# A change to a kernel

A Trainium2 kernel in raw Bass. Each change is traced through the code before it is run; then its result is given, and at the end why.

## The inputs

From the reference program:

~~~python
kernel_name = 'mk_flamingo_gated_d1_seqx_r4_5f485a'
~~~

The reference program's inputs, by name, type and shape:

~~~text
x: float32 [4, 512, 1024]
ctx_4096: float32 [4, 64, 1024]
g_xattn: float32 [1]
g_ffn: float32 [1]
L0_xattn_Wq: float32 [4096, 1024]
L0_xattn_Wk: float32 [1024, 1024]
L0_xattn_Wv: float32 [1024, 1024]
L0_xattn_Wd: float32 [1024, 4096]
L0_ffn_w_gate: float32 [512, 1024]
L0_ffn_s_wgate: float32 [512]
L0_ffn_w_up: float32 [512, 1024]
L0_ffn_s_wup: float32 [512]
L0_ffn_w_down: float32 [1024, 512]
L0_ffn_s_wdown: float32 [1024]
L0_ffn_inv_gate: float32 [1024]
L0_ffn_inv_up: float32 [1024]
L0_ffn_inv_inter: float32 [512]
~~~

## The kernel

This version passes the check below. Parts that the changes do not touch are left out, as marked.

~~~python
from contextlib import ExitStack
import numpy as np
import concourse.bass as bass
from concourse import mybir
F32 = mybir.dt.float32
F32R = mybir.dt.float32r
BF16 = mybir.dt.bfloat16
ACT = mybir.ActivationFunctionType
ALU = mybir.AluOpType
AX_X = mybir.AxisListType.X
P = 128
BATCH, SEQ, DIM = 4, 512, 1024
HEADS, KV_HEADS, HD, KEYS = 32, 8, 128, 64
FFN = 512
HALVES = 2
EC = DIM // P
FC = FFN // P
HTOK = BATCH * SEQ // HALVES
HTILES = HTOK // P
TILES = HALVES * HTILES
PTILES = SEQ // P
HKEYS = BATCH * KEYS // HALVES
PAIRS = HEADS // 2
GROUPS = KV_HEADS
HB = BATCH // HALVES
BT = SEQ // P
UPG = 2 * HB
UNITS = GROUPS * UPG
OPG = HB * 2 * BT
VPG = 8
WDS = 3
CH = 512
# ... lines 33 to 40 stand in the diff
QMAX = 127.0
LIMIT = 10.0
MASKED = -3.0e38
# ... lines 44 to 63 left out
def gated_block(nc, x, ctx_t, g_att, g_ffn, wq_t, wk_t, wv_t, wd_t, wg_t, wu_t, wo_t,
                s_gate, s_up, s_down, inv_gate, inv_up, inv_inter, consts, out):
    kv_dram = nc.dram_tensor("kv_scratch", (HALVES * GROUPS, P, 3, HKEYS), F32, kind="Internal").ap()
    x1_dram = nc.dram_tensor("x1_scratch", (TILES, P, DIM), F32, kind="Internal").ap()
    root = ExitStack()
    with root:
        def sem(name):
            return root.enter_context(nc.semaphore(name))
        def sb(stack, name, shape, dt):
            return stack.enter_context(nc.sbuf_tensor(name, [P] + shape, dt))
# ... lines 74 to 98 left out
        with ExitStack() as s:
# ... lines 100 to 110 left out
            wq_hi = sb(s, "wq_hi", [2, EC * 256], F32R)
# ... lines 112 to 114 left out
            wd_hi = sb(s, "wd_hi", [WDS, CH], F32R)
            with ExitStack() as over:
                wd_raw = sb(over, "wd_raw", [WDS, CH], F32)
            wd_lo = sb(s, "wd_lo", [WDS, CH], F32R)
            rot = sb(s, "rot", [2, 2, CH], F32)
            red = sb(s, "red", [3, 2 * BT], F32)
            xn = sb(s, "xn", [DIM], F32)
# ... lines 122 to 130 stand in the diff
            ib = sb(s, "ib", [2, FFN], BF16)
            qi = sb(s, "qi", [2, FC, P], BF16)
            xi = sb(s, "xi", [2, FFN], F32)
            sb(s, "gap_a", [TO_XT - FAR], F32)
            xa = sb(s, "xa", [2, DIM], F32)
# ... lines 136 to 146 stand in the diff
            v_sd = sb(s, "v_sd", [DIM], F32)
# ... lines 148 to 154 stand in the diff
        eps_set, gate_done = sem("eps_set"), sem("gate_done")
        ctx_hi_done = sem("ctx_hi_done")
        ctx_lo_done = [sem("ctx_lo_done0"), sem("ctx_lo_done1")]
# ... lines 158 to 164 left out
        norm2_done = sem("norm2_done")
        xt_ps, xt_hi_done, xt_lo_done = sem("xt_ps"), sem("xt_hi_done"), sem("xt_lo_done")
        wq_in = [sem(f"wq_in{k}") for k in range(2)]
        wd_in = [sem(f"wd_in{k}") for k in range(WDS)]
# ... lines 169 to 171 left out
        qa_done, q_done = sem("qa_done"), sem("q_done")
        ropea_done, ropeb_done, rope_done = sem("ropea_done"), sem("ropeb_done"), sem("rope_done")
        s_done, mask_done, max_done, sub_done, exp_done = sem("s_done"), sem("mask_done"), sem("max_done"), sem("sub_done"), sem("exp_done")
        sum_done, rcp_done, share_done, p_done = sem("sum_done"), sem("rcp_done"), sem("share_done"), sem("p_done")
        pt_ps, pt_hi_done, pt_lo_done = sem("pt_ps"), sem("pt_hi_done"), sem("pt_lo_done")
        vw_ps, vw_hi_done, vw_lo_done = sem("vw_ps"), sem("vw_hi_done"), sem("vw_lo_done")
# ... lines 178 to 184 stand in the diff
        amax_done, imax_done = sem("amax_done"), sem("imax_done")
        scale_done, inv_done, rg_done, ru_done = sem("scale_done"), sem("inv_done"), sem("rg_done"), sem("ru_done")
        tg_ps, tu_ps, qg_done, qu_done = sem("tg_ps"), sem("tu_ps"), sem("qg_done"), sem("qu_done")
# ... lines 188 to 193 left out
        Q_BANK, S_BANK, T_BANK, O_BANK, V_BANK = 0, 2, 3, 4, 6
# ... lines 195 to 208 left out
            if t < 3:
                return rot[:, t - 1, :, :].rearrange("p a n -> p (a n)")
            return far[:, 2 * (t - 3), :]
# ... lines 212 to 218 stand in the diff
            def load_ctx(c):
                rows = slice(c * EC // 2, (c + 1) * EC // 2)
                sp.dma_start(ctx[:, rows, :], ctx_t[:, rows, :]).then_inc(ctx_in[c], 16)
            load_ctx(0)
            for b in range(KVB):
# ... lines 224 to 232 left out
                if b == 1:
                    sp.dma_start(gates[:, 0:1], g_att.partition_broadcast(P)).then_inc(gate_in, 16)
                    sp.dma_start(gates[:, 1:2], g_ffn.partition_broadcast(P)).then_inc(gate_in, 16)
                sp.dma_start(acc[:, b, :], x[b, :, :]).then_inc(x_in[b], 16)
            def load_wq(pair):
                dst = wq_raw[:, pair % 2, :].rearrange("p (c j h d) -> p c j h d", j=2, h=2, d=64)
                src = wq_t[pair % PAIRS, :, :].rearrange("p (c h j d) -> p c h j d", h=2, j=2, d=64)
                for h in range(2):
                    for j in range(2):
                        sp.dma_start(dst[:, :, j, h, :], src[:, :, h, j, :]).then_inc(wq_in[pair % 2], 16)
            def load_wd(v):
                g, n, p, hd = (v // VPG) % GROUPS, (v % VPG) // 4, (v // 2) % 2, v % 2
                k = 2 * n + hd
                sp.dma_start(wd_raw[:, v % WDS, :], wd_t[2 * g + p, :, k * CH:(k + 1) * CH]).then_inc(wd_in[v % WDS], 16)
# ... lines 247 to 249 left out
            def store(part, src):
                for h in range(HALVES):
                    sp.dma_start(kv_dram[h * GROUPS:(h + 1) * GROUPS, :, part, :].rearrange("g p k -> p g k"),
                                 src[:, :, h * HKEYS:(h + 1) * HKEYS]).then_inc(kv_store, 16)
# ... lines 254 to 264 left out
            def load_k(gg):
                for r in range(2):
                    for j in range(2):
                        src = kv_dram[gg, j * 64:(j + 1) * 64, 0, :].rearrange("p (b k) -> p b k", b=HB)
                        dst = kblk[r * 64:(r + 1) * 64, j, 1:3, :] if r else kblk[0:64, j, 0:4:3, :]
                        sp.dma_start(dst, src).then_inc(k_in, 16)
# ... lines 271 to 278 left out
            def next_values(gg):
                if gg < HALVES * GROUPS:
                    sp.wait_ge(vw_ps, VPG * gg)
                    load_v(gg)
            def store_rows(half, t):
                sp.wait_ge(o_done, (half * GROUPS + GROUPS - 1) * OPG + (t // BT) * 2 * BT + BT + t % BT + 1)
                sp.dma_start(x1_dram[half * HTILES + t, :, :], acc[:, t, :]).then_inc(x1_store[t], 16)
            load_k(0)
            load_v(0)
            for half in range(HALVES):
                for u in range(UNITS):
                    unit, gg = half * UNITS + u, half * GROUPS + u // UPG
                    if u % 2 == 0 and unit // 2 + 1 < HALVES * PAIRS:
                        if unit >= 2:
                            sp.wait_ge(q_done, unit)
# ... lines 294 to 310 left out
                    if u == 3 and half == 1:
                        for t in range(HTILES):
                            sp.wait_ge(x1_store[t], 16)
                            sp.wait_ge(part_done, TILES + t + 1)
                            sp.dma_start(acc[:, t, :], x[HTILES + t, :, :]).then_inc(x_in[t], 16)
                if half == 0:
                    sp.wait_ge(part_done, TILES)
# ... lines 318 to 320 left out
                    sp.wait_ge(s_done, UNITS)
# ... lines 322 to 324 left out
                    next_values(GROUPS)
                    sp.wait_ge(xt_ps, HTILES + 1)
                    sp.dma_start(xn[:, :], x[TILES - 1, :, :]).then_inc(xl_in[HTILES - 1], 16)
                    sp.wait_ge(o_ps, GROUPS * OPG - 2 * BT)
                    for t in range(3, HTILES - 1):
                        sp.dma_start(rows_of(1, t), x[HTILES + t, :, :]).then_inc(xl_in[t], 16)
                    for t in range(HTILES):
# ... lines 332 to 345 stand in the diff
                sp.wait_ge(x1_store[n % HTILES], 16 * (n // HTILES + 1))
                sp.dma_start(xa[:, n % 2, :], x1_dram[n, :, :]).then_inc(xa_in[n % 2], 16)
            def load_sum(n):
                if there(n - 2):
                    sp.wait_ge(sum2_done, n - 1)
                sp.dma_start(xb[:, n % 2, :], x1_dram[n, :, :]).then_inc(xb_in[n % 2], 16)
# ... lines 352 to 363 stand in the diff
            for k in range(4):
                sp.wait_ge(out_store[k], 16 * (TILES // 4))
        @block.tensor
        def _(pe):
            def three(dst, a_hi, a_lo, b_hi, b_lo, start, stop):
                pe.matmul(dst, a_hi, b_hi, start=start, stop=False)
                pe.matmul(dst, a_hi, b_lo, start=False, stop=False)
# ... lines 371 to 398 left out
            def turn_rows(half, t):
# ... lines 400 to 402 left out
                if half == 1 and t == 0:
                    pe.wait_ge(ropeb_done, UNITS)
                if half == 1 and t == BT:
                    pe.wait_ge(o_done, GROUPS * OPG)
                if half == 1 and t == BT + 1:
                    pe.wait_ge(vw_lo_done, 2 * GROUPS * VPG)
# ... lines 409 to 411 left out
            def queries(unit, part):
                half, b, pair, slot = unit // UNITS, unit % 2, unit // 2, (unit // 2) % 2
                j, c = part // 4, part % 4
                if j == 0 and c == 0:
                    if unit % UNITS < 2:
                        pe.wait_ge(xt_lo_done, half * HTILES + (b + 1) * BT)
# ... lines 418 to 428 left out
                if c == 3:
                    ins.then_inc(q_done if j else qa_done, 1)
            def score(unit):
# ... lines 432 to 442 left out
            def turn_probs(unit):
                pe.wait_ge(p_done, unit + 1)
                if unit:
                    pe.wait_ge(pt_lo_done, unit)
                for t in range(BT):
                    ins = pe.transpose(p_turned[:, t * P:(t + 1) * P], prob[:, 2 * t:2 * t + 2, :].rearrange("p a b -> p (a b)"), ident)
                ins.then_inc(pt_ps, 1)
            def values(gg, i):
                v, hd = gg * VPG + i, i % 2
                if i == 0:
                    pe.wait_ge(v_in, 32 * (gg + 1))
                pe.wait_ge(wd_lo_done, v + 1)
                if v >= 2:
                    pe.wait_ge(vw_lo_done, 2 * (v - 1))
                keys = slice(hd * KEYS, hd * KEYS + HKEYS)
                three(bank(V_BANK + i % 2), v_t[:, 0, keys], v_t[:, 1, keys], wd_hi[:, v % WDS, :], wd_lo[:, v % WDS, :],
                      True, True).then_inc(vw_ps, 1)
            def outputs(gg, c):
# ... lines 461 to 467 left out
                cols, dst = slice(n * CH, (n + 1) * CH), bank(O_BANK + c % 2)
# ... lines 469 to 474 left out
            def slot(half, u):
# ... lines 476 to 548 left out
                if kind == 3:
# ... lines 550 to 557 left out
                    if filled:
                        outputs(gg - 1, 15)
                    turn_probs(unit - 2)
                    queries(unit, 3)
                    score(unit - 1)
                    queries(unit, 4)
                    values(gg, 4)
                    queries(unit, 5)
# ... lines 566 to 603 stand in the diff
                pe.wait_ge(qg_done, n + 1)
                if there(n - 1):
                    pe.wait_ge(go_done, n)
                for ec in range(EC):
                    ins = pe.matmul(bank(4), qg[:, n % 2, ec, :], wg[:, ec, :], start=(ec == 0), stop=(ec == EC - 1))
                ins.then_inc(g_ps, 1)
            def up(n):
                if n == 0:
                    pe.wait_ge(fw_in[1], 16)
# ... lines 613 to 618 left out
            def down(n):
                if n == 0:
                    pe.wait_ge(fw_in[2], 16)
# ... lines 622 to 627 left out
            def turn_gate(n):
                pe.wait_ge(rg_done, n + 1)
                for ec in range(EC):
                    ins = pe.transpose(bank(0, 2)[:, ec * P:(ec + 1) * P], xg[:, n % 2, ec * P:(ec + 1) * P], ident)
                ins.then_inc(tg_ps, 1)
            def turn_up(n):
                pe.wait_ge(ru_done, n + 1)
                for ec in range(EC):
                    ins = pe.transpose(bank(2, 2)[:, ec * P:(ec + 1) * P], xu[:, n % 2, ec * P:(ec + 1) * P], ident)
                ins.then_inc(tu_ps, 1)
            def turn_inter(n):
                pe.wait_ge(ri_done, n + 1)
                if there(n - 1):
                    pe.wait_ge(r_done, n)
# ... lines 642 to 648 stand in the diff
                    gate(s - 1)
                    up(s - 1)
                if there(s):
                    turn_gate(s)
                if there(s - 2):
                    turn_inter(s - 2)
                if there(s):
                    turn_up(s)
        @block.scalar
        def _(act):
            def split_ctx(c):
                rows = slice(c * EC // 2, (c + 1) * EC // 2)
                act.wait_ge(ctx_in[c], 16)
                act.activation(ctx_hi[:, rows, :], ctx[:, rows, :], ACT.Copy).then_inc(ctx_hi_done, 1)
# ... lines 663 to 669 left out
            def split_wq(pair, k):
                cols = slice(k * CH, (k + 1) * CH)
                act.wait_ge(wq_in[pair % 2], 64 * (pair // 2 + 1))
                act.activation(wq_hi[:, pair % 2, cols], wq_raw[:, pair % 2, cols], ACT.Copy).then_inc(wq_hi_done, 1)
            def split_wd(v):
                if v < HALVES * GROUPS * VPG:
                    act.wait_ge(wd_in[v % WDS], 16 * (v // WDS + 1))
                    act.activation(wd_hi[:, v % WDS, :], wd_raw[:, v % WDS, :], ACT.Copy).then_inc(wd_hi_done, 1)
# ... lines 678 to 690 left out
            def root(n, half):
                act.wait_ge(stat_done, HTILES * n)
                act.activation(newton[:, 0, :], mv[:, half * HTILES:(half + 1) * HTILES, 1], ACT.Sqrt, bias=eps[:, 0:1]).then_inc(root_done, 1)
            root(1, 0)
            act.wait_ge(gate_in, 32)
            act.activation(gates[:, :], gates[:, :], ACT.Tanh).then_inc(gate_done, 1)
            def copy_rows(half, t):
                act.wait_ge(xt_ps, half * HTILES + t + 1)
                act.activation(xt_hi[:, :, t * P:(t + 1) * P],
                               turn_banks(half, t).rearrange("p (c n) -> p c n", c=EC), ACT.Copy).then_inc(xt_hi_done, 1)
            def copy_probs(unit):
                p, b, gg = (unit // HB) % 2, unit % HB, unit // UPG
                act.wait_ge(pt_ps, unit + 1)
                if gg >= 1:
                    act.wait_ge(o_ps, (gg - 1) * OPG + (b + 1) * 2 * BT)
                act.activation(pt_hi[:, p, b, :], p_turned, ACT.Copy).then_inc(pt_hi_done, 1)
            def copy_values(gg, i):
                n, p, hd = i // 4, (i // 2) % 2, i % 2
                act.wait_ge(vw_ps, gg * VPG + i + 1)
                if gg >= 1:
                    act.wait_ge(o_ps, (gg - 1) * OPG + (3 + n) * BT)
                cols = slice(n * CH, (n + 1) * CH)
                for bl in range(HB):
                    rows = slice(64 * ((hd + bl) % 2), 64 * ((hd + bl) % 2) + 64)
                    act.activation(vw_hi[rows, p, bl, cols], bank(V_BANK + i % 2)[rows, :], ACT.Copy).then_inc(vw_hi_done, 1)
            def exponential(unit):
                act.wait_ge(sub_done, unit + 1)
                act.activation(prob[:, :, :], prob[:, :, :], ACT.Exp, scale=SCALE).then_inc(exp_done, 1)
# ... lines 719 to 721 left out
            def slot(half, u):
# ... lines 723 to 754 left out
                if kind == 3:
# ... lines 756 to 761 left out
                    copy_probs(unit - 2)
                    next_wq(unit, 3)
                    split_wd(VPG * gg + 6)
                    exponential(unit - 1)
                    copy_values(gg, 4)
                    copy_values(gg, 5)
                if half == 0 and u == UNITS - 2:
# ... lines 769 to 797 stand in the diff
                    act.wait_ge(xg_done, n - 1)
                    act.wait_ge(xu_done, n - 1)
                if n == HTILES:
                    act.wait_ge(norm2_done, 2)
                act.activation(yb[:, n % 2, :], xa[:, n % 2, :], ACT.Identity, scale=rstd2[:, n:n + 1],
                               bias=shift2[:, n:n + 1]).then_inc(y_done, 1)
            def evacuate_gate(n):
                act.wait_ge(tg_ps, n + 1)
                act.activation(qg[:, n % 2, :, :].rearrange("p c n -> p (c n)"), bank(0, 2), ACT.Copy, bias=-MAGIC).then_inc(qg_done, 1)
            def evacuate_up(n):
                act.wait_ge(tu_ps, n + 1)
                act.activation(qu[:, n % 2, :, :].rearrange("p c n -> p (c n)"), bank(2, 2), ACT.Copy, bias=-MAGIC).then_inc(qu_done, 1)
# ... lines 810 to 812 left out
            def round_rows(n):
                act.wait_ge(inv_done, n + 1)
                act.activation(xg[:, n % 2, :], xg[:, n % 2, :], ACT.Copy, scale=sc[:, n % 2, 4:5], bias=MAGIC).then_inc(rg_done, 1)
                act.activation(xu[:, n % 2, :], xu[:, n % 2, :], ACT.Copy, scale=sc[:, n % 2, 5:6], bias=MAGIC).then_inc(ru_done, 1)
            def round_inter(n):
                act.wait_ge(iinv_done, n + 1)
                act.activation(xi[:, n % 2, :], xi[:, n % 2, :], ACT.Copy, scale=sc[:, n % 2, 7:8], bias=MAGIC).then_inc(ri_done, 1)
            def silu(n):
                act.wait_ge(go_done, n + 1)
# ... lines 822 to 830 stand in the diff
                    evacuate_gate(s - 1)
                    evacuate_up(s - 1)
                if there(s + 1):
                    rows(s + 1)
                if there(s):
                    round_rows(s)
                if there(s - 2):
# ... lines 838 to 843 stand in the diff
                pool.tensor_tensor(dst, full, hi.bitcast(F32), ALU.subtract).then_inc(done, 1)
            pool.wait_ge(ctx_hi_done, 2)
            lower(ctx_lo[:, EC // 2:, :], ctx[:, EC // 2:, :], ctx_hi[:, EC // 2:, :], ctx_lo_done[1])
            def split_wq(pair, k):
                cols = slice(k * CH, (k + 1) * CH)
                pool.wait_ge(wq_hi_done, 4 * pair + k + 1)
                lower(wq_lo[:, pair % 2, cols], wq_raw[:, pair % 2, cols], wq_hi[:, pair % 2, cols], wq_lo_done)
            def split_wd(v):
                if v < HALVES * GROUPS * VPG:
                    pool.wait_ge(wd_hi_done, v + 1)
                    lower(wd_lo[:, v % WDS, :], wd_raw[:, v % WDS, :], wd_hi[:, v % WDS, :], wd_lo_done)
# ... lines 855 to 857 left out
            def add_turned(unit):
                pool.wait_ge(ropeb_done, unit + 1)
                pool.tensor_tensor(rot[:, 0, :, :], rot[:, 0, :, :], rot[:, 1, :, :], ALU.add).then_inc(rope_done, 1)
            def slot(half, u):
# ... lines 862 to 870 left out
                if kind == 1:
# ... lines 872 to 874 left out
                    if unit > 1:
                        split_wd(VPG * gg + 1)
                        split_wd(VPG * gg + 2)
                if kind == 2:
# ... lines 879 to 884 stand in the diff
                    split_wd(VPG * gg + 4)
                    next_wq(unit, 2)
                    split_wd(VPG * gg + 5)
                    next_wq(unit, 3)
                    split_wd(VPG * gg + 6)
            for t in range(BT):
                split_wq(0, t)
                if t < WDS:
                    split_wd(t)
            for half in range(HALVES):
                for u in range(UNITS):
                    slot(half, u)
# ... lines 897 to 905 stand in the diff
                    pool.wait_ge(tu_ps, n - 1)
                pool.tensor_tensor(xu[:, n % 2, :], yb[:, n % 2, :], v_iu[:, :], ALU.mult).then_inc(xu_done, 1)
# ... lines 908 to 911 left out
            def scale_inter(n):
                pool.wait_ge(ib_done, n + 1)
                if there(n - 2):
                    pool.wait_ge(ti_ps, n - 1)
                pool.tensor_tensor(xi[:, n % 2, :], ib[:, n % 2, :], v_ii[:, :], ALU.mult).then_inc(xi_done, 1)
            def add_rows(n):
# ... lines 918 to 924 stand in the diff
                    scale_up(s)
                if there(s - 2):
# ... lines 927 to 929 left out
        def _(dve):
            dve.memset(eps[:, 0:1], EPS).then_inc(eps_set, 1)
            def lower(dst, full, hi, done):
                dve.tensor_tensor(dst, full, hi.bitcast(F32), ALU.subtract).then_inc(done, 1)
# ... lines 934 to 938 left out
            def kv_rows(m):
# ... lines 940 to 948 left out
                src, a, b = (v.rearrange("p (g d) -> p g d", g=2) for v in (bank(m % 2)[:, 0:KVC], kv_a[:, :], kv_b[:, :]))
                dve.tensor_tensor(a, src, kcos, ALU.mult).then_inc(small_done, 1)
                for d, e in ((slice(0, 64), slice(64, 128)), (slice(64, 128), slice(0, 64))):
                    dve.tensor_tensor(b[:, :, d], src[:, :, e], ksin[:, :, d], ALU.mult).then_inc(small_done, 1)
                small += 3
                dve.wait_ge(small_done, small)
                dve.tensor_tensor(kv_a[:, :], kv_a[:, :], kv_b[:, :], ALU.add).then_inc(kv_dve, 1)
# ... lines 956 to 965 left out
            def aggregate(half, parts):
                dve.wait_ge(part_done, parts)
                for t in range(half * HTILES, (half + 1) * HTILES):
                    dve.bn_aggr(mv[:, t, :], stat[:, 2 * t:2 * t + 2, :]).then_inc(stat_done, 1)
            def reciprocal_root(n, half, done):
# ... lines 971 to 976 left out
                dve.scalar_tensor_tensor(out=newton[:, 2, :], in0=mv[:, half * HTILES:(half + 1) * HTILES, 1], scalar=eps[:, 0:1],
                                         in1=newton[:, 2, :], op0=ALU.add, op1=ALU.mult).then_inc(small_done, 1)
                dve.wait_ge(small_done, small + 3)
                dve.tensor_scalar(newton[:, 2, :], newton[:, 2, :], -0.5, 1.5, ALU.mult, ALU.add).then_inc(small_done, 1)
# ... lines 981 to 984 left out
            def second_norm(n, half):
                reciprocal_root(n, half, rstd2)
                tiles = slice(half * HTILES, (half + 1) * HTILES)
                dve.scalar_tensor_tensor(out=shift2[:, tiles], in0=mv[:, tiles, 0], scalar=-1.0, in1=rstd2[:, tiles],
                                         op0=ALU.mult, op1=ALU.mult).then_inc(norm2_done, 1)
# ... lines 990 to 1008 left out
            def normalise(half, t):
                tile = half * HTILES + t
                if half == 0:
                    if t == HTILES - 1:
                        dve.wait_ge(xt_ps, 1)
                    src = acc[:, t, :]
                else:
                    dve.wait_ge(xl_in[t], 16)
                    src = rows_of(half, t)
                dve.tensor_scalar(rows_of(half, t), src, mv[:, tile, 0:1], rstd1[:, tile:tile + 1],
                                  ALU.subtract, ALU.mult).then_inc(xn_done, 1)
            def lower_rows(half, t):
                dve.wait_ge(xt_hi_done, half * HTILES + t + 1)
                lower(xt_lo[:, :, t * P:(t + 1) * P], turn_banks(half, t).rearrange("p (c n) -> p c n", c=EC),
                      xt_hi[:, :, t * P:(t + 1) * P], xt_lo_done)
# ... lines 1024 to 1029 left out
            def turn_second(unit):
                dve.wait_ge(q_done, unit + 1)
                if unit:
                    dve.wait_ge(rope_done, unit)
                dve.tensor_tensor(rot[:, 1, :, :], bank(Q_BANK + 1).unsqueeze(1).broadcast_to([P, 2, SEQ]),
                                  cst[:, C_ROPE:C_ROPE + 2 * SEQ].rearrange("p (a n) -> p a n", a=2), ALU.mult).then_inc(ropeb_done, 1)
            def softmax_a(unit):
# ... lines 1037 to 1048 left out
            def softmax_b(unit):
# ... lines 1050 to 1058 left out
            def lower_probs(unit):
                p, b = (unit // HB) % 2, unit % HB
                dve.wait_ge(pt_hi_done, unit + 1)
                lower(pt_lo[:, p, b, :], p_turned, pt_hi[:, p, b, :], pt_lo_done)
            def lower_values(gg, i):
                n, p, hd = i // 4, (i // 2) % 2, i % 2
                cols = slice(n * CH, (n + 1) * CH)
                for bl in range(HB):
                    rows = slice(64 * ((hd + bl) % 2), 64 * ((hd + bl) % 2) + 64)
                    dve.wait_ge(vw_hi_done, 2 * (gg * VPG + i) + bl + 1)
                    lower(vw_lo[rows, p, bl, cols], bank(V_BANK + i % 2)[rows, :], vw_hi[rows, p, bl, cols], vw_lo_done)
            def add(gg, c):
                b, n, t = c // (2 * BT), (c // BT) % 2, c % BT
                tile, cols = b * BT + t, slice(n * CH, (n + 1) * CH)
                dve.wait_ge(o_ps, gg * OPG + c + 1)
                if gg % GROUPS == 0 and n == 0:
                    dve.wait_ge(x_in[tile], 16 * (gg // GROUPS + 1))
                dve.tensor_tensor(acc[:, tile, cols], bank(O_BANK + c % 2), acc[:, tile, cols], ALU.add).then_inc(o_done, 1)
            def new_statistics(half, tiles):
                for t in tiles:
                    dve.wait_ge(o_done, (half * GROUPS + GROUPS - 1) * OPG + (t // BT) * 2 * BT + BT + t % BT + 1)
                    statistics(half * HTILES + t, acc[:, t, :])
            def slot(half, u):
# ... lines 1082 to 1150 left out
                if half == 0 and u == UNITS - 1:
                    reciprocal_root(2, 1, rstd1)
                if half == 1 and u == 1:
                    new_statistics(0, range(0, BT))
                if half == 1 and u == 2:
                    new_statistics(0, range(BT, HTILES))
# ... lines 1157 to 1213 stand in the diff
                dve.wait_ge(y_done, n + 1)
                if there(n - 2):
                    dve.wait_ge(tg_ps, n - 1)
                dve.tensor_tensor(xg[:, n % 2, :], yb[:, n % 2, :], v_ig[:, :], ALU.mult).then_inc(xg_done, 1)
# ... lines 1218 to 1222 left out
            def scales(n):
                k = n % 2
                dve.wait_ge(xu_done, n + 1)
                greatest(sc[:, k, 1:2], xu[:, k, :], amax_done)
                dve.wait_ge(amax_done, 2 * n + 2)
                dve.tensor_scalar(sc[:, k, 2:4], sc[:, k, 0:2], 1.0 / QMAX, 1e-8, ALU.mult, ALU.max).then_inc(scale_done, 1)
                dve.wait_ge(scale_done, n + 1)
                dve.reciprocal(sc[:, k, 4:6], sc[:, k, 2:4]).then_inc(inv_done, 1)
            def scale_of_inter(n):
                k = n % 2
                dve.wait_ge(imax_done, n + 1)
                dve.tensor_scalar(sc[:, k, 6:7], sc[:, k, 6:7], 1.0 / QMAX, 1e-8, ALU.mult, ALU.max).then_inc(iscale_done, 1)
                dve.wait_ge(iscale_done, n + 1)
                dve.reciprocal(sc[:, k, 7:8], sc[:, k, 6:7]).then_inc(iinv_done, 1)
                dve.tensor_tensor(gscale[:, k:k + 1], sc[:, k, 6:7], gates[:, 1:2], ALU.mult).then_inc(ogate_done, 1)
            def out_rows(n):
                dve.wait_ge(ogate_done, n + 1)
                if there(n - 4):
                    dve.wait_ge(out_store[n % 4], 16 * (n // 4))
                dve.wait_ge(dn_ps, n + 1)
                dve.scalar_tensor_tensor(out=result(n), in0=bank(6, 2), scalar=gscale[:, n % 2:n % 2 + 1], in1=v_sd[:, :],
                                         op0=ALU.mult, op1=ALU.mult).then_inc(r_done, 1)
# ... lines 1245 to 1251 stand in the diff
            def up_rows(n):
                k = n % 2
# ... lines 1254 to 1268 stand in the diff
                    greatest(sc[:, s % 2, 6:7], xi[:, s % 2, :], imax_done)
                if there(s - 3):
                    out_rows(s - 3)
                if there(s - 2):
                    scale_of_inter(s - 2)
# ... lines 1274 to 1279 stand in the diff
    from concourse.bass_utils import run_bass_kernel_spmd
    def rows(w, n):
        return np.ascontiguousarray(np.asarray(w).T.reshape(n, P, -1).transpose(1, 0, 2))
    a = {}
    a["x"] = np.ascontiguousarray(np.asarray(x).reshape(TILES, P, DIM))
    a["ctx_t"] = rows(np.asarray(ctx_4096).reshape(BATCH * KEYS, DIM), EC)
# ... lines 1286 to 1301 left out
~~~

## The check

Each version is built for the chip and then run in the instruction-level simulator with its race detector on. The run must end, and the outputs must be finite and agree with the reference within bounds. A version can fail by a data race, a semaphore race, a deadlock, NaN or inf, wrong values, a read of memory that it has not written, or a refusal by the build. The simulator fills memory that was never written with NaN and refuses most reads of bytes that still belong to an earlier tile.

## Change 1, to the kernel above

~~~diff
--- before.py
+++ after.py
@@ -33,8 +33,8 @@
 KVC = 256
 KVB = 2 * DIM // KVC
 TO_XT = 8 * CH + 8 * DIM + 4 * P + 2 * (HKEYS + KEYS) + CH
-FAR = 5 * DIM + 11 * FFN + FC * P
-NEAR = 7 * DIM + 18
+FAR = 6 * DIM + 9 * FFN
+NEAR = 14 * DIM + 3 * FFN + 18
 SCALE = floatSCALE = float(HD) ** -0.5
 EPS = 1e-5
 MAGIC = 12582912.0
@@ -122,9 +122,7 @@
             acc = sb(s, "acc", [HTILES, DIM], F32)
         with ExitStack() as s:
             xb = sb(s, "xb", [2, DIM], F32)
-            res = sb(s, "res", [2, DIM], F32)
-            qg = sb(s, "qg", [2, EC, P], BF16)
-            qu = sb(s, "qu", [2, EC, P], BF16)
+            res = sb(s, "res", [4, DIM], F32)
             go = sb(s, "go", [2, FFN], F32)
             uo = sb(s, "uo", [2, FFN], F32)
             sl = sb(s, "sl", [2, FFN], F32)
@@ -136,11 +134,10 @@
             yb = sb(s, "yb", [2, DIM], BF16)
             xg = sb(s, "xg", [2, DIM], F32)
             xu = sb(s, "xu", [2, DIM], F32)
+            qg = sb(s, "qg", [2, EC, P], BF16)
+            qu = sb(s, "qu", [2, EC, P], BF16)
             sc = sb(s, "sc", [2, 8], F32)
             gscale = sb(s, "gscale", [2], F32)
-            sb(s, "gap_b", [EC * HTOK - NEAR], F32)
-            wg = sb(s, "wg", [EC, FFN], BF16)
-            wu = sb(s, "wu", [EC, FFN], BF16)
             wo = sb(s, "wo", [FC, DIM], BF16)
             v_ig = sb(s, "v_ig", [DIM], F32)
             v_iu = sb(s, "v_iu", [DIM], F32)
@@ -148,7 +145,10 @@
             v_ii = sb(s, "v_ii", [FFN], F32)
             v_sg = sb(s, "v_sg", [FFN], F32)
             v_su = sb(s, "v_su", [FFN], F32)
-            res_far = sb(s, "res_far", [2, DIM], F32)
+            sb(s, "gap_b", [2 * EC * HTOK - NEAR], F32)
+            wg = sb(s, "wg", [EC, FFN], BF16)
+            sb(s, "gap_c", [EC * 256], F32)
+            wu = sb(s, "wu", [EC, FFN], BF16)
         cst_in, kcst_in, gate_in = sem("cst_in"), sem("kcst_in"), sem("gate_in")
         ctx_in = [sem("ctx_in0"), sem("ctx_in1")]
         kv_in = [sem("kv_in0"), sem("kv_in1")]
@@ -178,7 +178,7 @@
         o_ps, o_done = sem("o_ps"), sem("o_done")
         x1_store = [sem(f"x1_store{t}") for t in range(HTILES)]
         fw_in = [sem("fw_in0"), sem("fw_in1"), sem("fw_in2")]
-        fv_in, fs_in = sem("fv_in"), sem("fs_in")
+        fv_in, fs_in, fp_in = sem("fv_in"), sem("fs_in"), sem("fp_in")
         xa_in = [sem("xa_in0"), sem("xa_in1")]
         xb_in = [sem("xb_in0"), sem("xb_in1")]
         y_done, xg_done, xu_done = sem("y_done"), sem("xg_done"), sem("xu_done")
@@ -212,7 +212,7 @@
         def there(n):
             return 0 <= n < TILES
         def result(n):
-            return (res if n % 4 < 2 else res_far)[:, n % 2, :]
+            return res[:, n % 4, :]
         block = root.enter_context(nc.Block())
         @block.sync
         def _(sp):
@@ -332,14 +332,16 @@
                         store_rows(0, t)
             sp.wait_ge(q_done, HALVES * UNITS)
             sp.wait_ge(x1_store[0], 16)
+            sp.dma_start(xa[:, 0, :], x1_dram[0, :, :]).then_inc(xa_in[0], 16)
+            for dst, src in ((v_ig, inv_gate), (v_iu, inv_up)):
+                sp.dma_start(dst[:, :], src.partition_broadcast(P)).then_inc(fp_in, 16)
             sp.wait_ge(x1_store[1], 16)
-            for k in range(2):
-                sp.dma_start(xa[:, k, :], x1_dram[k, :, :]).then_inc(xa_in[k], 16)
-            for dst, src in ((v_ig, inv_gate), (v_iu, inv_up), (v_sd, s_down), (v_ii, inv_inter)):
-                sp.dma_start(dst[:, :], src.partition_broadcast(P)).then_inc(fv_in, 16)
+            sp.dma_start(xa[:, 1, :], x1_dram[1, :, :]).then_inc(xa_in[1], 16)
             for dst, src in ((v_sg, s_gate), (v_su, s_up)):
                 sp.dma_start(dst[:, :], src.partition_broadcast(P)).then_inc(fs_in, 16)
-            for t in range(HTILES):
+            for dst, src in ((v_ii, inv_inter), (v_sd, s_down)):
+                sp.dma_start(dst[:, :], src.partition_broadcast(P)).then_inc(fv_in, 16)
+            for t in range(BT):
                 store_rows(1, t)
             def load_rows(n):
                 sp.wait_ge(y_done, n - 1)
@@ -352,12 +354,16 @@
             def store_out(n):
                 sp.wait_ge(sum2_done, n + 1)
                 sp.dma_start(out[n, :, :], result(n)).then_inc(out_store[n % 4], 16)
-            for s in range(-1, TILES + 5):
+            load_rows(2)
+            load_rows(3)
+            for t in range(BT, HTILES):
+                store_rows(1, t)
+            for s in range(1, TILES + 5):
                 if there(s - 5):
                     store_out(s - 5)
                 if there(s - 3):
                     load_sum(s - 3)
-                if there(s + 3) and s + 3 >= 2:
+                if there(s + 3):
                     load_rows(s + 3)
             for k in range(2):
                 sp.wait_ge(xa_in[k], 16 * (TILES // 2))
@@ -566,38 +572,6 @@
                     queries(unit, 6)
                     values(gg, 5)
                     queries(unit, 7)
-            def last_outputs(half):
-                unit, gg = (half + 1) * UNITS, (half + 1) * GROUPS
-                turn_probs(unit - 2)
-                values(gg - 1, 6)
-                outputs(gg - 1, 0)
-                values(gg - 1, 7)
-                outputs(gg - 1, 1)
-                score(unit - 1)
-                outputs(gg - 1, 2)
-                if half == 0:
-                    turn_rows(1, 0)
-                for c in range(3, 6):
-                    outputs(gg - 1, c)
-                if half == 0:
-                    turn_rows(1, 1)
-                outputs(gg - 1, 6)
-                if half == 0:
-                    turn_rows(1, 2)
-                outputs(gg - 1, 7)
-                turn_probs(unit - 1)
-                for c in range(8, 13):
-                    outputs(gg - 1, c)
-                if half == 0:
-                    turn_rows(1, 3)
-                for c in range(13, 16):
-                    outputs(gg - 1, c)
-            for t in range(BT):
-                turn_rows(0, t)
-            for half in range(HALVES):
-                for u in range(UNITS):
-                    slot(half, u)
-                last_outputs(half)
             def gate(n):
                 if n == 0:
                     pe.wait_ge(fw_in[0], 16)
@@ -642,7 +616,45 @@
                 for c in range(FC):
                     ins = pe.transpose(bank(6)[:, c * P:(c + 1) * P], xi[:, n % 2, c * P:(c + 1) * P], ident)
                 ins.then_inc(ti_ps, 1)
-            for s in range(TILES + 4):
+            def last_outputs(half):
+                unit, gg = (half + 1) * UNITS, (half + 1) * GROUPS
+                turn_probs(unit - 2)
+                values(gg - 1, 6)
+                outputs(gg - 1, 0)
+                values(gg - 1, 7)
+                outputs(gg - 1, 1)
+                score(unit - 1)
+                outputs(gg - 1, 2)
+                if half == 0:
+                    turn_rows(1, 0)
+                for c in range(3, 6):
+                    outputs(gg - 1, c)
+                if half == 0:
+                    turn_rows(1, 1)
+                outputs(gg - 1, 6)
+                if half == 0:
+                    turn_rows(1, 2)
+                outputs(gg - 1, 7)
+                turn_probs(unit - 1)
+                if half == 1:
+                    turn_gate(0)
+                for c in range(8, 11):
+                    outputs(gg - 1, c)
+                if half == 1:
+                    turn_up(0)
+                for c in range(11, 13):
+                    outputs(gg - 1, c)
+                if half == 0:
+                    turn_rows(1, 3)
+                for c in range(13, 16):
+                    outputs(gg - 1, c)
+            for t in range(BT):
+                turn_rows(0, t)
+            for half in range(HALVES):
+                for u in range(UNITS):
+                    slot(half, u)
+                last_outputs(half)
+            for s in range(1, TILES + 4):
                 if there(s - 3):
                     down(s - 3)
                 if there(s - 1):
@@ -769,29 +781,6 @@
                     root(2, 1)
                 if half == 1 and u == 3:
                     root(3, 0)
-            def last_outputs(half):
-                unit, gg = (half + 1) * UNITS, (half + 1) * GROUPS
-                copy_probs(unit - 2)
-                copy_values(gg - 1, 6)
-                split_wd(VPG * gg - 1)
-                copy_values(gg - 1, 7)
-                exponential(unit - 1)
-                if half == 0:
-                    for t in range(3):
-                        copy_rows(1, t)
-                copy_probs(unit - 1)
-                if half == 0:
-                    copy_rows(1, 3)
-            for t in range(BT):
-                copy_rows(0, t)
-                split_wq(0, t)
-                if t < WDS:
-                    split_wd(t)
-            for half in range(HALVES):
-                for u in range(UNITS):
-                    slot(half, u)
-                last_outputs(half)
-            act.wait_ge(norm2_done, 1)
             def rows(n):
                 act.wait_ge(xa_in[n % 2], 16 * (n // 2 + 1))
                 if there(n - 2):
@@ -822,9 +811,36 @@
                 if there(n - 2):
                     act.wait_ge(it_done, n - 1)
                 act.activation(sl[:, n % 2, :], go[:, n % 2, :], ACT.Silu).then_inc(sl_done, 1)
-            rows(0)
-            root(4, 1)
-            for s in range(TILES + 3):
+            def last_outputs(half):
+                unit, gg = (half + 1) * UNITS, (half + 1) * GROUPS
+                copy_probs(unit - 2)
+                copy_values(gg - 1, 6)
+                split_wd(VPG * gg - 1)
+                copy_values(gg - 1, 7)
+                if half == 1:
+                    act.wait_ge(norm2_done, 1)
+                    rows(0)
+                exponential(unit - 1)
+                if half == 1:
+                    rows(1)
+                if half == 0:
+                    for t in range(3):
+                        copy_rows(1, t)
+                if half == 1:
+                    round_rows(0)
+                copy_probs(unit - 1)
+                if half == 0:
+                    copy_rows(1, 3)
+            for t in range(BT):
+                copy_rows(0, t)
+                split_wq(0, t)
+                if t < WDS:
+                    split_wd(t)
+            for half in range(HALVES):
+                for u in range(UNITS):
+                    slot(half, u)
+                last_outputs(half)
+            for s in range(1, TILES + 3):
                 if there(s - 3):
                     evacuate_inter(s - 3)
                 if there(s - 1):
@@ -838,6 +854,8 @@
                     round_inter(s - 2)
                 if there(s - 1):
                     silu(s - 1)
+                if s == 3:
+                    root(4, 1)
         @block.gpsimd
         def _(pool):
             def lower(dst, full, hi, done):
@@ -879,6 +897,10 @@
                     add_turned(unit - 1)
                     next_wq(unit, 0)
                     next_wq(unit, 1)
+                    if half == 1 and u == UNITS - 2:
+                        pool.wait_ge(q_done, unit)
+                        pool.dma_start(wg[:, :, :].rearrange("p c n -> p (c n)"), wg_t).then_inc(fw_in[0], 16)
+                        pool.dma_start(wu[:, :, :].rearrange("p c n -> p (c n)"), wu_t).then_inc(fw_in[1], 16)
                 if kind == 3:
                     split_wd(VPG * gg + 3)
                     add_turned(unit - 1)
@@ -897,9 +919,8 @@
                 add_turned((half + 1) * UNITS - 1)
                 split_wd((half + 1) * GROUPS * VPG - 1)
             pool.wait_ge(q_done, HALVES * UNITS)
-            for k, (dst, src) in enumerate(((wg, wg_t), (wu, wu_t), (wo, wo_t))):
-                pool.dma_start(dst[:, :, :].rearrange("p c n -> p (c n)"), src).then_inc(fw_in[k], 16)
-            pool.wait_ge(fv_in, 16 * 4)
+            pool.dma_start(wo[:, :, :].rearrange("p c n -> p (c n)"), wo_t).then_inc(fw_in[2], 16)
+            pool.wait_ge(fp_in, 32)
             def scale_up(n):
                 pool.wait_ge(y_done, n + 1)
                 if there(n - 2):
@@ -918,7 +939,10 @@
                 pool.wait_ge(r_done, n + 1)
                 pool.wait_ge(xb_in[n % 2], 16 * (n // 2 + 1))
                 pool.tensor_tensor(result(n), result(n), xb[:, n % 2, :], ALU.add).then_inc(sum2_done, 1)
-            for s in range(TILES + 5):
+            scale_up(0)
+            scale_up(1)
+            pool.wait_ge(fv_in, 32)
+            for s in range(2, TILES + 5):
                 if there(s - 5):
                     add_rows(s - 5)
                 if there(s):
@@ -1157,57 +1181,6 @@
                     aggregate(0, TILES + HTILES)
                 if half == 1 and u == UPG + 1:
                     second_norm(3, 0)
-            def last_outputs(half):
-                unit, gg = (half + 1) * UNITS, (half + 1) * GROUPS
-                turn_second(unit - 1)
-                lower_probs(unit - 2)
-                lower_values(gg - 1, 6)
-                add(gg - 1, 0)
-                lower_values(gg - 1, 7)
-                add(gg - 1, 1)
-                if half == 0:
-                    normalise(1, 0)
-                softmax_a(unit - 1)
-                add(gg - 1, 2)
-                if half == 0:
-                    lower_rows(1, 0)
-                add(gg - 1, 3)
-                add(gg - 1, 4)
-                softmax_b(unit - 1)
-                if half == 0:
-                    normalise(1, 1)
-                add(gg - 1, 5)
-                if half == 0:
-                    normalise(1, 2)
-                    lower_rows(1, 1)
-                add(gg - 1, 6)
-                if half == 0:
-                    lower_rows(1, 2)
-                add(gg - 1, 7)
-                lower_probs(unit - 1)
-                for c in range(8, 13):
-                    add(gg - 1, c)
-                    if half == 0 and c == 11:
-                        normalise(1, 3)
-                    if half == 1 and c < 12:
-                        new_statistics(1, [c - 8])
-                if half == 0:
-                    lower_rows(1, 3)
-                for c in range(13, 16):
-                    add(gg - 1, c)
-            dve.wait_ge(gate_done, 1)
-            for t in range(BT):
-                normalise(0, t)
-            for t in range(BT):
-                lower_rows(0, t)
-            for half in range(HALVES):
-                for u in range(UNITS):
-                    slot(half, u)
-                last_outputs(half)
-            new_statistics(1, range(BT, HTILES))
-            aggregate(1, 2 * TILES)
-            second_norm(4, 1)
-            dve.wait_ge(fv_in, 16 * 4)
             def greatest(top, src, done):
                 dve.tensor_reduce(top, src, AX_X, ALU.max, apply_absolute_value=True).then_inc(done, 1)
             def scale_gate(n):
@@ -1245,7 +1218,7 @@
             def gate_rows(n):
                 k = n % 2
                 if n == 0:
-                    dve.wait_ge(fs_in, 16 * 2)
+                    dve.wait_ge(fs_in, 32)
                 dve.wait_ge(g_ps, n + 1)
                 dve.scalar_tensor_tensor(out=go[:, k, :], in0=bank(4), scalar=sc[:, k, 2:3], in1=v_sg[:, :],
                                          op0=ALU.mult, op1=ALU.mult).then_inc(go_done, 1)
@@ -1254,15 +1227,70 @@
                 dve.wait_ge(u_ps, n + 1)
                 dve.scalar_tensor_tensor(out=uo[:, k, :], in0=bank(5), scalar=sc[:, k, 3:4], in1=v_su[:, :],
                                          op0=ALU.mult, op1=ALU.mult).then_inc(uo_done, 1)
-            for s in range(TILES + 4):
-                if there(s):
-                    scale_gate(s)
-                if there(s):
-                    dve.wait_ge(xg_done, s + 1)
-                    greatest(sc[:, s % 2, 0:1], xg[:, s % 2, :], amax_done)
+            def front(n):
+                scale_gate(n)
+                dve.wait_ge(xg_done, n + 1)
+                greatest(sc[:, n % 2, 0:1], xg[:, n % 2, :], amax_done)
+            def last_outputs(half):
+                unit, gg = (half + 1) * UNITS, (half + 1) * GROUPS
+                turn_second(unit - 1)
+                lower_probs(unit - 2)
+                lower_values(gg - 1, 6)
+                add(gg - 1, 0)
+                lower_values(gg - 1, 7)
+                add(gg - 1, 1)
+                if half == 0:
+                    normalise(1, 0)
+                softmax_a(unit - 1)
+                add(gg - 1, 2)
+                if half == 0:
+                    lower_rows(1, 0)
+                add(gg - 1, 3)
+                add(gg - 1, 4)
+                softmax_b(unit - 1)
+                if half == 0:
+                    normalise(1, 1)
+                add(gg - 1, 5)
+                if half == 1:
+                    dve.wait_ge(fp_in, 32)
+                    front(0)
+                if half == 0:
+                    normalise(1, 2)
+                    lower_rows(1, 1)
+                add(gg - 1, 6)
+                if half == 0:
+                    lower_rows(1, 2)
+                if half == 1:
+                    scales(0)
+                add(gg - 1, 7)
+                lower_probs(unit - 1)
+                for c in range(8, 13):
+                    add(gg - 1, c)
+                    if half == 0 and c == 11:
+                        normalise(1, 3)
+                if half == 1:
+                    front(1)
+                if half == 0:
+                    lower_rows(1, 3)
+                for c in range(13, 16):
+                    add(gg - 1, c)
+                if half == 1:
+                    scales(1)
+            dve.wait_ge(gate_done, 1)
+            for t in range(BT):
+                normalise(0, t)
+            for t in range(BT):
+                lower_rows(0, t)
+            for half in range(HALVES):
+                for u in range(UNITS):
+                    slot(half, u)
+                last_outputs(half)
+            for s in range(1, TILES + 4):
+                if there(s) and s >= 2:
+                    front(s)
                 if there(s - 2):
                     limit(s - 2)
-                if there(s):
+                if there(s) and s >= 2:
                     scales(s)
                 if there(s - 2):
                     dve.wait_ge(xi_done, s - 1)
@@ -1274,6 +1302,12 @@
                 if there(s - 1):
                     gate_rows(s - 1)
                     up_rows(s - 1)
+                if s < 3:
+                    new_statistics(1, range((s - 1) * BT, s * BT))
+                if s == 2:
+                    aggregate(1, 2 * TILES)
+                if s == 4:
+                    second_norm(4, 1)
 def kernel(x, ctx_4096, g_xattn, g_ffn, L0_xattn_Wq, L0_xattn_Wk, L0_xattn_Wv, L0_xattn_Wd, L0_ffn_w_gate, L0_ffn_s_wgate,
            L0_ffn_w_up, L0_ffn_s_wup, L0_ffn_w_down, L0_ffn_s_wdown, L0_ffn_inv_gate, L0_ffn_inv_up, L0_ffn_inv_inter):
     import concourse.bacc as bacc
~~~

### Trace

1. Inventory, in diff order.
- FAR and NEAR are redefined.
- The feed-forward stack gets `res` as [4, DIM], with `qg` and `qu` moved near. `wo` and the vectors now precede gap_b, `wg` follows it, gap_c is new, and `wu` comes last.
- Semaphore `fp_in` is new, and `result` uses n % 4.
- SP reorders the xa, vector and x1 stores. load_rows(2) and load_rows(3) come before the loop, which starts at 1.
- PE last_outputs moves and gains turn_gate(0) (banks 0-1) and turn_up(0) (banks 2-3). Its loop starts at 1.
- ACT last_outputs gains rows(0), rows(1) and round_rows(0). root(4,1) moves to s == 3.
- Pool loads wg and wu at half 1, u == UNITS-2, and wo later. scale_up(0) and scale_up(1) come before its loop.
- DVE last_outputs gains front and scales for rows 0 and 1. Second-half statistics move to s = 1, 2, aggregate to s = 2, second_norm(4, 1) to s = 4.

2. Layout constants. DIM = 1024, FFN = 512; sizes in 4-byte words.
Before: xb 2048, res 2048, qg 1024, qu 1024, go/uo/sl 3072, ib 512, qi 512, xi 1024, sum 11264. Old FAR = 5120 + 5632 + 512 = 11264, an exact match, so gap_a puts `xa` at word TO_XT.
After: xb 2048, res 4096, go/uo/sl 3072, ib 512, qi 512, xi 1024, sum 11264 again. New FAR = 6144 + 4608 = 10752. That is 512 words too small. gap_a is `TO_XT - FAR`, so `xa` now starts at TO_XT + 512.

3. Is NEAR off the other way, cancelling it? xa 2048, yb 1024, xg 2048, xu 2048, qg 1024, qu 1024, sc 16, gscale 2, wo 2048, v_ig/v_iu/v_sd 3072, v_ii/v_sg/v_su 1536: 15890. NEAR = 14336 + 1536 + 18 = 15890, exact. No cancellation. gap_b = 16384 - 15890 = 494, so `wg` starts at TO_XT + 512 + 16384.

4. What lies there? The name TO_XT and `2 * EC * HTOK` = 16384 words describe xt_hi and xt_lo (8192 each). gap_c of EC*256 = 2048 words is one slot of a `[2, EC * 256]` wq buffer. The plan is thus wg on slot 0 of one wq buffer, gap_c on its slot 1, wu on slot 0 of the next. The declarations in lines 100 to 110 and 112 to 114 are left out; `wq_hi` is printed between them, and wq_lo is presumably next, as wd_hi is followed by wd_raw under `over` and by wd_lo. wg holds 8*512 bf16 = 2048 words, so with the shift it covers words 512..2559 of the wq buffer: the last 512 words lie in slot 1. wu likewise spills 512 words into slot 1 of the second buffer.

5. When are these bytes written? At half = 1, u = 30, unit = 62, Pool runs `pool.wait_ge(q_done, unit)`, then the two DMAs. q_done >= 62 means units 0..61 have finished, pairs 0..30. Unit 62 is pair 31, slot 31 % 2 = 1. queries(62, ...) and queries(63, ...) still read slot 1 of wq_hi and wq_lo. For the intended slot 0 the wait suffices: pair 30 is finished and no pair 32 is loaded (`unit // 2 + 1 < HALVES * PAIRS`). For the spilled 2 KiB of slot 1 it does not, since only q_done >= 64 would cover pair 31. Nothing holds the DMA back, nor do queries of units 62 and 63 wait on fw_in. The DMA writes and the PE reads are unordered, and any overwritten weights would also corrupt the queries.

6. Do the xt overlays suffer as well? SP loads xa and the vectors after `sp.wait_ge(q_done, HALVES * UNITS)`, and Pool loads wo after the same count. Those bytes are free then even when shifted by 512 words. Only the early wg and wu loads are exposed.

7. Banks for the early turns. turn_gate(0) writes banks 0-1 after score(63); rg_done comes from round_rows(0), after DVE's scales(0), which is behind turn_second(63). This closes. turn_up(0) writes bank 3, holding p_turned of unit 63; it follows outputs 8 to 10, which consume pt of b = 1. Their waits (lines 461 to 467) are left out, but they need pt_lo of unit 63, so lower_probs has read the bank.

8. Does gate(0) wait for the last adds? Its printed waits are `fw_in[0]` 16 and `qg_done` 1. qg_done reaches 1 when ACT evacuates row 0, directly after copy_probs(63), because turn_gate(0) now runs before outputs 8. Previously rg_done came after DVE's scales(0), behind every add. Now gate(0) issues right behind outputs(15), whose operand bank is 5. add(15, 14) still reads bank 4 and add(15, 15) bank 5 (`O_BANK + c % 2`). outputs(15) can wait for add 13, the last reader of its own bank, and no printed wait covers add 14. up(0) writes bank 5 while add 15, which can start only after outputs(15), reads it. up's remaining waits are left out, and six lines fit qu_done, uo_done and the matmul loop, none tied to o_done. This is a second unordered pair; the Trainium skill's page on PSUM says engines meeting in one bank and quadrant collide and must be guarded by semaphore.

9. Deadlock check. rows(0) needs norm2_done 1 (second_norm(3,0) at u = 5) and xa_in[0] (after q_done 64). DVE's front(0) needs y_done 1 and fp_in 32. scales(0) needs xu_done 1 from Pool, which has passed q_done and fp_in. round_rows(0) then runs, copy_probs(63) follows, and PE's turn_gate(0) gets rg_done. SP's store_rows(1, 3) needs add 7, which follows scales(0). No cycle appears.

10. Later rows. rows(8) waits norm2_done 2. ACT reaches it at s = 7, and second_norm(4,1) runs on DVE at s = 4, after root(4,1) at ACT s = 3, itself after aggregate at s = 2. The order resolves. fp_in, fs_in and fv_in each count two DMAs to 32, awaited in full.

11. Weighing. The 512-word error in FAR pushes wg and wu into the live slot 1 of the wq buffers while PE still needs pair 31. It holds on every schedule as an unordered pair and is met first, at unit 62. gate(0) and up(0) against the final adds comes next. Stale or damaged query weights would give wrong values, but the race detector should speak earlier. The forecast is a data race.

Verdict before the run: it fails with a data race (chance of passing: 4 in 100).

### Result

The version failed with a data race.

~~~text
RaceCondition: Single-core race (core 0)
WRITE(wg) without proper synchronization with prior op READ(wq_hi) which is PE instruction #6002, but this WRITE is only synchronized with PE instructions through #6000. The current op is SDMA packets on SWDGE queue 0 (qPoolDynamic) engines 0,1,2,3,4,5,6,7,8,9,10,11,12,13,14,15 (#0 on engine 0).
Prior Instruction I-8006 :  PE Matmult out=[dt.float32@psum_set:[[4096, 128], [1, 512]]] in=[dt.float32r@xt_lo_set:[[8192, 128], [1, 512]], dt.float32r@wq_hi_set+2048:[[4096, 128], [1, 128]]] start_tensor_calc=False stop_tensor_calc=False tile_size=(128, 128) tile_position=(0, 0) 
Current Instruction I-11577 :  PL DMACopy wait:S[q_done]>=62 out=[dt.bfloat16@wg_set:[[4096, 128], [1, 4096]]] in=[dt.float32@in_wg_t_set:[[4096, 128], [1, 4096]]] queue=qPoolDynamic mode=Copy oob_is_err=True cce_op=AluOpType.bypass single_packet=False ant_dge_precooked=False  update:S[fw_in0]+=16
~~~

## Trying a fix

Steps 2 to 5: `FAR` is 10752 against 11264 declared words, so `wg` runs 512 words into slot 1. The message's `wq_hi_set+2048` is that slot, read by PE #6002, while `q_done` >= 62 covers only #6000. Step 8's banks 4 and 5 also need a wait on `o_done`.

~~~diff
--- before.py
+++ after.py
@@ -34,5 +34,5 @@
 KVB = 2 * DIM // KVC
 TO_XT = 8 * CH + 8 * DIM + 4 * P + 2 * (HKEYS + KEYS) + CH
-FAR = 6 * DIM + 9 * FFN
+FAR = 6 * DIM + 10 * FFN
 NEAR = 14 * DIM + 3 * FFN + 18
 SCALE = floatSCALE = float(HD) ** -0.5
@@ -576,4 +576,5 @@
                 if n == 0:
                     pe.wait_ge(fw_in[0], 16)
+                    pe.wait_ge(o_done, HALVES * GROUPS * OPG)
                 pe.wait_ge(qg_done, n + 1)
                 if there(n - 1):
~~~

`FAR` becomes 6144 + 5120 = 11264, so `wg` and `wu` should occupy only slot 0, whose last pair the wait for 62 covers. The new wait for 256 adds holds `gate(0)`, and `up(0)` behind it, until banks 4 and 5 are read. Add 15 needs only `outputs` already issued and DVE work that does not depend on `gate(0)`, so no cycle arises. Left-out allocations and waits are the remaining risk, a modest one. Chance of passing: 85 in 100.

The patched version failed with a data race.

~~~text
RaceCondition: Single-core race (core 0)
WRITE(wg) without proper synchronization with prior op READ(wq_hi) which is PE instruction #6002, but this WRITE is only synchronized with PE instructions through #6000. The current op is SDMA packets on SWDGE queue 0 (qPoolDynamic) engines 0,1,2,3,4,5,6,7,8,9,10,11,12,13,14,15 (#0 on engine 0).
Prior Instruction I-8006 :  PE Matmult out=[dt.float32@psum_set:[[4096, 128], [1, 512]]] in=[dt.float32r@xt_lo_set:[[8192, 128], [1, 512]], dt.float32r@wq_hi_set+2048:[[4096, 128], [1, 128]]] start_tensor_calc=False stop_tensor_calc=False tile_size=(128, 128) tile_position=(0, 0) 
[cut]
~~~

### A second try, on top of the first

The first patch fell short: its 512-word correction was right by the code's sums, yet the same pair is reported, so that cause did not explain all of the overlap. The visible part of the message, cut after the prior instruction, again has PE #6002 reading `wq_hi_set+2048`, slot 1, while `q_done` >= 62 covers only #6000. `wg` holds 2048 words, exactly one slot, so a start even one word past `wq_hi` enters slot 1. Its place rests on a chain of sums from the base through `TO_XT`, `gap_a` and `gap_b`; `gscale` is 2 words and `gap_b` 494, and padding of such odd sizes is a likely source of the remainder. A repair can tie `wg` to `wq_hi` itself. The `over` idiom used for `wd_raw` does this, and also places `gap_c` and `wu` behind it without any odd size.

~~~diff
--- before.py
+++ after.py
@@ -109,4 +109,8 @@
             xt_hi = sb(s, "xt_hi", [EC, HTOK], F32R)
             xt_lo = sb(s, "xt_lo", [EC, HTOK], F32R)
+            with ExitStack() as over:
+                wg = sb(over, "wg", [EC, FFN], BF16)
+                sb(over, "gap_c", [EC * 256], F32)
+                wu = sb(over, "wu", [EC, FFN], BF16)
             wq_hi = sb(s, "wq_hi", [2, EC * 256], F32R)
             with ExitStack() as over:
@@ -146,8 +150,4 @@
             v_sg = sb(s, "v_sg", [FFN], F32)
             v_su = sb(s, "v_su", [FFN], F32)
-            sb(s, "gap_b", [2 * EC * HTOK - NEAR], F32)
-            wg = sb(s, "wg", [EC, FFN], BF16)
-            sb(s, "gap_c", [EC * 256], F32)
-            wu = sb(s, "wu", [EC, FFN], BF16)
         cst_in, kcst_in, gate_in = sem("cst_in"), sem("kcst_in"), sem("gate_in")
         ctx_in = [sem("ctx_in0"), sem("ctx_in1")]
~~~

`wg` now starts where `wq_hi` starts and fills its slot 0. `gap_c` covers slot 1, and `wu` starts 4096 words in, where `wq_hi` ends, on slot 0 of the buffer that likely follows. The wait for 62 covers both slots, so the loads stay early. The feed-forward stack only shrinks. The risks are the order of the left-out declarations after `wq_hi` and a later race that the first message hid; neither looks likely. Chance of passing: 77 in 100.

The patched version passed the check.

The run confirms that tying `wg` to `wq_hi` removes the reported race (not run on a chip). It cures the fault and keeps both early loads. Padding as the remainder, and the buffer after `wq_hi`, are guesses at code left out. The first forecast's "occupy only slot 0" was false. No run tested the `o_done` wait alone; it also holds `gate(0)` for add 15, which reads bank 5. `NEAR` is now unused in the printed lines; enlarging it might also have served if padding was the remainder.

## Why change 1 failed

The deciding rule is the race detector's: a write must be ordered after an earlier read of the same bytes. In the kernel before the change, the `wg` load came after `pool.wait_ge(q_done, HALVES * UNITS)`, so its exact address did not matter to the queries. A chip could be harmed too, since by the Trainium skill's overview engines are ordered only through semaphores, and the DMA could replace live query weights.

The trace in hindsight. The forecast of a data race was right. Steps 2 and 5 decided it: the buffers do not end where the constants say, and the wait for 62 leaves pair 31 unprotected.

Step 3's "15890. NEAR = 14336 + 1536 + 18 = 15890, exact" adds up as declared sizes, but the first try showed that exact declared sizes do not put `wg` on slot 0. If tensors are padded to 32 bytes, which is not printed, `gscale` takes 8 words and gap_b 496, 8 words more in all; the "words 512..2559" of step 4 would then be 520..2567. Step 4 also guessed the buffer order; the message settles that `wg` overlaps `wq_hi`, while the place of `wu` in the failing version stays open.

Step 8's second fault leaned partly on left-out lines of `outputs` and `up`. No run reported it, since the race on `wg` came first. The patched version does not have it: its wait counts 2 * 8 * 16 = 256 adds before gate(0), and up(0) follows on PE.

To carry over. When gap constants place new buffers over old ones, re-add every buffer in allocated bytes, padding included, or tie the new buffer to the old one's start, and check that an early load's wait covers every slot its bytes touch.
